# A change to a kernel

A Trainium2 kernel in Tile. Each change is traced through the code before it is run; then its result is given, and at the end why.

## The inputs

From the reference program:

~~~python
kernel_name = 'mk_cond_seq_d1_seqx_r2_b22e02'
~~~

The reference program's inputs, by name, type and shape:

~~~text
x: float32 [2, 2048, 576]
cond_1152: float32 [2, 576]
L0_cond_W_qkv: float32 [576, 1728]
L0_cond_b_qkv: float32 [1728]
L0_cond_W_proj: float32 [576, 576]
L0_cond_b_proj: float32 [576]
L0_cond_W_fc1: float32 [576, 2304]
L0_cond_b_fc1: float32 [2304]
L0_cond_W_fc2: float32 [2304, 576]
L0_cond_b_fc2: float32 [576]
L0_cond_W_ada: float32 [576, 3456]
L0_cond_b_ada: float32 [3456]
~~~

## The kernel

This version passes the check below. Parts that the changes do not touch are left out, as marked.

~~~python
import math
from contextlib import ExitStack
import concourse.bass as bass
import concourse.tile as tile
from concourse import mybir
from concourse.bass import ds, ts
from concourse.masks import make_identity
from concourse._compat import with_exitstack
F32 = mybir.dt.float32
AF = mybir.ActivationFunctionType
ALU = mybir.AluOpType
AX = mybir.AxisListType
PSUM = bass.MemoryType.PSUM
DRAM = bass.MemoryType.DRAM
P = 128
EPS = 1e-06
@with_exitstack
def dit_block_kernel(
    ctx: ExitStack,
    tc: tile.TileContext,
    x: bass.AP,
    cond: bass.AP,
# ... lines 23 to 33 left out
):
    nc = tc.nc
    B, L, C = x.shape
    H = 16
    D = C // H
    FF = w_fc1.shape[1]
    SCALE = D ** (-0.5)
    KC = (C + P - 1) // P
    KL = C - (KC - 1) * P
    CP = KC * P
    QB = 512
    NQB = L // QB
    TB = QB // P
    HA = D + 1
    NF = FF // P
    C2 = C // 2
    HALF = L // 2
    NG = HALF // (2 * P)
    def seq(ins):
        return tc.keep_in_program_order(ins)
    def rows(kc):
        return P if kc < KC - 1 else KL + 1
    def pieces(w):
        return w[0 : (KC - 1) * P].rearrange("(kc p) n -> p kc n", p=P), w[(KC - 1) * P : C]
    const = ctx.enter_context(tc.tile_pool(name="const", bufs=1))
    scratch = ctx.enter_context(tc.tile_pool(name="scratch", bufs=1, space=DRAM))
    qk_d = [scratch.tile([2 * C, L], F32, name=f"qk_d{b}") for b in range(B)]
    v_d = [scratch.tile([L, H * HA], F32, name=f"v_d{b}") for b in range(B)]
    wpr_d = [scratch.tile([C + 1, C], F32, name=f"wpr_d{b}") for b in range(B)]
    w2_d = [scratch.tile([FF, C], F32, name=f"w2_d{b}") for b in range(B)]
    gb_d = [scratch.tile([C], F32, name=f"gb_d{b}") for b in range(B)]
    NB = B * NQB
    o_d = [scratch.tile([C, QB], F32, name=f"o_d{k}") for k in range(NB)]
    sum_d = [scratch.tile([H, QB], F32, name=f"sum_d{k}") for k in range(NB)]
    rec_d = [scratch.tile([H, QB], F32, name=f"rec_d{k}") for k in range(NB)]
    m_d = [scratch.tile([P, TB], F32, name=f"m_d{u}") for u in range(NB * H)]
    ident = const.tile([P, P], F32, name="ident")
    make_identity(nc, ident)
    qscale = const.tile([P, 1], F32, name="qscale")
    nc.vector.memset(qscale, 1.0)
    nc.vector.memset(qscale[0:64, :], SCALE)
    mod = const.tile([P, 4, KC, B], F32, name="mod")
    nc.vector.memset(mod, 0.0)
    nc.vector.memset(mod[KL : KL + 1, :, KC - 1, :], 1.0)
    def stats_of(pool, src, mv, name):
        st = pool.tile([P, 2, nc.vector.BN_STATS_DIM], F32, tag="st", name=f"st_{name}", bufs=4)
        for n in range(2):
            seq(nc.vector.bn_stats(out=st[:, n, :], in_=src[:, ts(n, C2)]))
        seq(nc.vector.bn_aggr(out=mv, in_=st))
    def rstd_of(pool, mvs, name):
        n = mvs.shape[1]
        rs = pool.tile([P, TB], F32, tag="rs", name=f"rs_{name}", bufs=2)
        y = rs[:, :n]
        v = pool.tile([P, TB], F32, tag="va", name=f"va_{name}", bufs=2)[:, :n]
        t = pool.tile([P, TB], F32, tag="te", name=f"te_{name}", bufs=2)[:, :n]
        whole = lambda a: a.bitcast(mybir.dt.int32)
        seq(nc.vector.tensor_scalar_add(v, mvs[:, :, 1], EPS))
        seq(nc.vector.tensor_single_scalar(whole(t), whole(v), 1, op=ALU.arith_shift_right))
# ... lines 92 to 96 left out
        for _ in range(3):
# ... lines 98 to 100 left out
        nm = pool.tile([P, TB], F32, tag="nm", name=f"nm_{name}", bufs=2)
# ... lines 102 to 106 left out
        return rs, nm
    def modulated(dst, pt, norm, kc, b, on_act):
        sc, sh = (mod[:, 2 * norm + i, kc, b : b + 1] for i in range(2))
        if on_act:
            seq(nc.scalar.activation(dst, pt, AF.Identity, bias=sh, scale=sc))
        else:
            seq(nc.vector.tensor_scalar(dst, pt, sc, sh, op0=ALU.mult, op1=ALU.add))
    with ExitStack() as front:
        enter = front.enter_context
        ps_w = enter(tc.tile_pool(name="ps_w", bufs=3, space=PSUM))
        ps_b = enter(tc.tile_pool(name="ps_b", bufs=2, space=PSUM))
        def wide(name):
            return ps_w.tile([P, 2, 512], F32, tag="w", name=name)
        def bank(name):
            return ps_b.tile([P, 512], F32, tag="b", name=name)
        evp = enter(tc.tile_pool(name="ev", bufs=4))
        wq_p = enter(tc.tile_pool(name="wqkv", bufs=1))
        hp = enter(tc.tile_pool(name="h", bufs=2))
        lnp = enter(tc.tile_pool(name="ln", bufs=4))
        ap = enter(tc.tile_pool(name="ada", bufs=1))
        awp = enter(tc.tile_pool(name="ada_w", bufs=2))
        wgp = enter(tc.tile_pool(name="wg", bufs=3))
        c_in = ap.tile([B, CP], F32, name="c_in")
        nc.vector.memset(c_in, 0.0)
        nc.vector.memset(c_in[:, C : C + 1], 1.0)
        c_raw = ap.tile([B, C], F32, name="c_raw")
        seq(nc.sync.dma_start(out=c_raw, in_=cond))
        def load_ada(part):
            cols = ts(part, C)
            wa = awp.tile([P, KC, C], F32, tag="wa", name=f"wa_{part}")
            main, last = pieces(w_ada)
            seq(nc.sync.dma_start(out=wa[:, 0 : KC - 1, :], in_=main[:, :, cols]))
            seq(nc.sync.dma_start(out=wa[0:KL, KC - 1, :], in_=last[:, cols]))
            seq(nc.sync.dma_start(out=wa[KL : KL + 1, KC - 1, :], in_=b_ada[cols].unsqueeze(0)))
            return wa
        def queries_keys_values(b, tb):
            mvs = lnp.tile([P, TB, nc.vector.BN_AGGR_DIM], F32, tag="mv", name=f"mv_{b}_{tb}", bufs=2)
            xts, xns = [], []
            for i in range(TB):
                xt = lnp.tile([P, C], F32, tag="xt", name=f"xt_{b}_{tb}_{i}", bufs=8)
# ... lines 147 to 152 left out
            for i in range(TB):
                xn = lnp.tile([P, CP], F32, tag="xn", name=f"xn_{b}_{tb}_{i}", bufs=6)
# ... lines 155 to 163 left out
            hT = hp.tile([P, KC, QB], F32, tag="hT", name=f"hT_{b}_{tb}")
# ... lines 165 to 170 left out
            for m in range(2 * C // P):
# ... lines 172 to 182 left out
                ev = evp.tile([P, QB], F32, tag="ev", name=f"ev_{b}_{tb}_{m}")
# ... lines 184 to 191 left out
            for i in range(TB):
# ... lines 193 to 205 left out
                vt = evp.tile([P, H, HA], F32, tag="vt", name=f"vt_{b}_{t}", bufs=3)
# ... lines 207 to 219 left out
        w_in = wq_p.tile([P, KC, 3 * C], F32, name="w_in")
        main, last = pieces(w_qkv)
# ... lines 222 to 230 left out
        pt = bank("pt_c")
        for kc in range(KC):
            seq(nc.tensor.transpose(pt[:, ts(kc, B)], c_in[:, ts(kc, P)], ident[:B, :B]))
        cT = ap.tile([P, KC, B], F32, name="cT")
        seq(nc.vector.tensor_copy(cT.rearrange("p k b -> p (k b)"), pt[:, 0 : KC * B]))
        c_bc = ap.tile([P, B, KC, P], F32, name="c_bc")
# ... lines 237 to 268 left out
        def gates(part, made):
            wa = was.pop(part)
            for b in range(B):
# ... lines 272 to 283 left out
                g = ap.tile([P, C], F32, name=f"gate_{part}_{b}")
# ... lines 285 to 291 left out
        def gated(jobs):
            ws = []
            def load(i):
                src, rows_, n = jobs[i][:3]
                w = wgp.tile([P, 3, C], F32, tag="wg_in", name=f"wgi_{i}")
                seq(nc.gpsimd.dma_start(out=w[:rows_, :n, :], in_=src))
                ws.append(w)
# ... lines 299 to 302 left out
            for i, (_, rows_, n, gs, dsts) in enumerate(jobs):
                if i + 2 < len(jobs):
                    load(i + 2)
                for b in range(B):
                    wg = wgp.tile([P, 3, C], F32, tag="wg", name=f"wg_{i}_{b}")
# ... lines 308 to 316 left out
        def later():
# ... lines 318 to 329 left out
            half = [ap.tile([P, C], F32, name=f"half_{b}") for b in range(B)]
            for b in range(B):
                seq(nc.vector.tensor_scalar_mul(half[b], g2[b], 0.5))
                r = ap.tile([1, C], F32, name=f"b2_{b}")
# ... lines 334 to 375 left out
        for _ in rest:
            pass
    NU = NB * H
    with ExitStack() as main_part:
        pool = lambda name, bufs, **kw: main_part.enter_context(
            tc.tile_pool(name=name, bufs=bufs, **kw)
        )
        ps_s = pool("ps_s", 2, space=PSUM)
        ps_f = pool("ps_f", 2, space=PSUM)
# ... lines 385 to 387 left out
        np_ = pool("n", 2)
        bp = pool("blk", 2)
        mp = pool("mlp", 2)
        xp = pool("xn", 4)
        class Unit:
            def __init__(self, u):
                self.u = u
                self.blk, self.h = divmod(u, H)
                self.b, self.qb = divmod(self.blk, NQB)
                self.es = {}
            def load_keys(self):
                u, b, h = self.u, self.b, self.h
                self.kT = kp.tile([P, HALF], F32, tag="kT", name=f"kT_{u}")
                self.qT = kp.tile([P, QB], F32, tag="qT", name=f"qT_{u}")
                for i in range(2):
                    at = ds(64 * i, D)
                    seq(
                        nc.sync.dma_start(
                            out=self.kT[at, :], in_=qk_d[b][ds(C + h * D, D), ts(i, HALF)]
                        )
                    )
                    seq(
                        nc.sync.dma_start(
                            out=self.qT[at, :], in_=qk_d[b][ds(h * D, D), ts(self.qb, QB)]
                        )
                    )
            def load_values(self):
                self.v = kp.tile([P, L // P * HA + 64 - HA], F32, tag="v", name=f"v_{self.u}")
                nt = L // P * HA
                seq(nc.vector.memset(self.v[:, nt:], 0.0))
                seq(
                    nc.sync.dma_start(
                        out=self.v[:, :nt].rearrange("p (t e) -> p t e", e=HA),
                        in_=v_d[self.b].rearrange("(t p) e -> p t e", p=P)[
                            :, :, ds(self.h * HA, HA)
                        ],
                    )
                )
            def scores(self, g):
                e = ep.tile([P, 2, 2, QB], F32, tag="e", name=f"e_{self.u}_{g}")
                self.es[g] = e
                tiles = []
                for j in range(2):
                    s = ps_s.tile([P, 2, 512], F32, tag="s", name=f"s_{self.u}_{g}_{j}")
                    for i in range(2):
                        at = ds(64 * i, D)
                        for c in range(2):
                            seq(
                                nc.tensor.matmul(
                                    s[ts(c, 64), i, :],
                                    lhsT=self.kT[at, ds((2 * g + j) * P + 64 * c, 64)],
                                    rhs=self.qT[at, :],
                                    start=True,
                                    stop=True,
                                )
                            )
                    tiles.append(s)
                return tiles
            def keep(self, g, tiles):
                for j, s in enumerate(tiles):
                    seq(nc.scalar.copy(self.es[g][:, j], s))
            def maxima(self, g):
                e = self.es[g].rearrange("p j i n -> p (j i n)")
                top = lambda out, x, y: seq(nc.vector.tensor_max(out, x, y))
                if g == 0:
                    return
                if g == 1:
                    self.acc = np_.tile([P, 4 * QB], F32, tag="acc", name=f"acc_{self.u}", bufs=1)
                    top(self.acc, self.es[0].rearrange("p j i n -> p (j i n)"), e)
                    return
                a = self.acc
                if g < NG - 1:
                    top(a, a, e)
                    return
                h = 2 * QB
                top(a[:, :h], a[:, :h], a[:, h:])
                top(a[:, :QB], a[:, :QB], a[:, QB:h])
                top(a[:, h:], e[:, :h], e[:, h:])
                top(a[:, h : h + QB], a[:, h : h + QB], a[:, h + QB :])
                self.am = a[:, :QB]
                top(self.am, a[:, :QB], a[:, h : h + QB])
            def turn(self):
                self.pt = bank(f"mt_{self.u}").rearrange("p (i n) -> p i n", i=TB)
                for i in range(TB):
                    seq(
                        nc.tensor.transpose(
                            self.pt[:, i, :],
                            self.am.rearrange("p (n i) -> p i n", i=TB)[:, i, :],
                            ident,
                        )
                    )
            def across(self):
                mx = np_.tile([P, TB], F32, tag="mx", name=f"mx_{self.u}")
                seq(nc.vector.tensor_reduce(out=mx, in_=self.pt, op=ALU.max, axis=AX.X))
                seq(nc.sync.dma_start(out=m_d[self.u], in_=mx))
                self.m = np_.tile([P, QB], F32, tag="m", name=f"m_{self.u}")
                flat = m_d[self.u].rearrange("p i -> (p i)")
                seq(nc.sync.dma_start(out=self.m, in_=flat.partition_broadcast(P)))
            def less(self, g):
                e = self.es[g].rearrange("p j i n -> p (j i) n")
                m = self.m.unsqueeze(1).to_broadcast([P, 4, QB])
                seq(nc.vector.tensor_sub(e, e, m))
            def exps(self, g):
                e = self.es[g].rearrange("p j i n -> p (j i n)")
                seq(nc.scalar.activation(e, e, AF.Exp))
            def weigh(self, g):
                if g == 0:
                    self.av = ps_v.tile([P, 2, 512], F32, tag="av", name=f"av_{self.u}")
                e = self.es.pop(g)
                for j in range(2):
                    for r in range(2):
                        for i in range(2):
                            c = 2 * g + j
                            seq(
                                nc.tensor.matmul(
                                    self.av[ts(i, 64), r, :],
                                    lhsT=self.v[ts(r, 64), ds((c + i * (HALF // P)) * HA, 64)],
                                    rhs=e[ts(r, 64), j, i, :],
                                    start=(c == 0),
                                    stop=(c == HALF // P - 1),
                                )
                            )
            def take(self):
                self.up = np_.tile([P, QB], F32, tag="up", name=f"up_{self.u}", bufs=1)
                seq(nc.scalar.copy(self.up, self.av[:, 0, :]))
                seq(nc.vector.tensor_add(self.up, self.up, self.av[:, 1, :]))
            def store(self):
                o = np_.tile([P, QB], F32, tag="o", name=f"o_{self.u}", bufs=1)
                seq(nc.scalar.copy(o[:HA, :], self.up[64 : 64 + HA, :]))
                seq(nc.vector.tensor_add(o[:HA, :], o[:HA, :], self.up[:HA, :]))
                seq(nc.sync.dma_start(out=o_d[self.blk][ts(self.h, D), :], in_=o[1:HA, :]))
                seq(nc.sync.dma_start(out=sum_d[self.blk][ds(self.h, 1), :], in_=o[0:1, :]))
        NT3 = 3
        state = {"wpr": None, "turn": 0}
        flat_rows = lambda t: t.rearrange("h (a x) -> (h a) x", x=H * QB // P)
        def bank(name):
            return ps_f.tile([P, 512], F32, tag="f", name=name)
        def room(name):
            if not state["busy"]:
                state["turn"] += 1
                if state["turn"] % 3:
                    t = ps_s.tile([P, 2, 512], F32, tag="s", name=name)
                    return [t[:, n, :] for n in range(2)]
            return [bank(f"{name}_{n}") for n in range(2)]
        def load_cols(key, w, bias, lo, n):
            t = mp.tile([P, KC, 2 * P], F32, tag="w1", name=f"w1_{key}_{lo}")
            main, last = pieces(w)
            cols = ds(lo, n)
            seq(nc.gpsimd.dma_start(out=t[:, 0 : KC - 1, :n], in_=main[:, :, cols]))
            seq(nc.gpsimd.dma_start(out=t[0:KL, KC - 1, :n], in_=last[:, cols]))
            seq(
                nc.gpsimd.dma_start(out=t[KL : KL + 1, KC - 1, :n], in_=bias[cols].unsqueeze(0))
            )
            return t
        def load_square(key, src):
            if state["wpr"] is None or state["wpr"][0] != key:
                t = bp.tile([P, KC, C], F32, tag="wpr", name=f"wpr_{key}", bufs=1)
                rest, bias = src
                main = rest[0 : (KC - 1) * P].rearrange("(kc p) n -> p kc n", p=P)
                seq(nc.gpsimd.dma_start(out=t[:, 0 : KC - 1, :], in_=main))
                seq(nc.gpsimd.dma_start(out=t[0:KL, KC - 1, :], in_=rest[(KC - 1) * P : C]))
                seq(nc.gpsimd.dma_start(out=t[KL : KL + 1, KC - 1, :], in_=bias))
                state["wpr"] = (key, t)
            return state["wpr"][1]
        def load_x(key, b, qb):
            xs = []
            for i in range(TB):
                t = bp.tile([P, C], F32, tag="x2", name=f"x2_{key}_{i}", bufs=6)
                seq(nc.gpsimd.dma_start(out=t, in_=x[b, ts(qb * TB + i, P), :]))
                xs.append(t)
            return xs
        def normed(key, xs, mvs):
            xns, by = [], []
            def make(lo, hi):
                if not by:
                    by.extend(rstd_of(bp, mvs, key))
                rs, nm = by
                for i in range(lo, hi):
                    xn = xp.tile([P, CP], F32, tag="xn", name=f"xn_{key}_{i}")
                    seq(nc.vector.memset(xn[:, C:CP], 0.0))
                    seq(
                        nc.scalar.activation(
                            xn[:, 0:C], xs[i], AF.Identity,
                            bias=nm[:, i : i + 1], scale=rs[:, i : i + 1],
                        )
                    )
                    xns.append(xn)
            half = TB // 2
            return xns, [lambda: make(0, half), lambda: make(half, TB)]
        def turned(key, xns, norm, b):
            h2 = bp.tile([P, KC, QB], F32, tag="big", name=f"h_{key}")
            state["h"] = h2
            for kc in range(0, KC, 2):
                n = min(2, KC - kc)
                pt = room(f"pt_{key}_{kc}")
                for j in range(n):
                    for i in range(TB):
                        seq(
                            nc.tensor.transpose(
                                pt[j][:, ts(i, P)], xns[i][:, ts(kc + j, P)], ident
                            )
                        )
                def take(kc=kc, n=n, pt=pt):
                    for j in range(n):
                        modulated(h2[:, kc + j, :], pt[j], norm, kc + j, b, True)
                yield 0.5 * n, take
        made = {}
        def tokens(b, tb):
            key = f"q{b}_{tb}"
            xs = load_x(key, b, tb)
            mvs = bp.tile([P, TB, nc.vector.BN_AGGR_DIM], F32, tag="mv", name=f"mv_{key}")
            yield
            yield
            for i in range(0, TB, 2):
                stats_of(bp, xs[i], mvs[:, i, :], f"{key}_{i}")
                stats_of(bp, xs[i + 1], mvs[:, i + 1, :], f"{key}_{i + 1}")
                yield
            made[key], steps = normed(key, xs, mvs)
            for f in steps:
                f()
                yield
        def projections(b, tb):
            key = f"q{b}_{tb}"
            wv = load_square("v", (w_qkv[:, 2 * C :], b_qkv[2 * C :].unsqueeze(0)))
            pairs = [(m, min(2, 2 * C // P - m)) for m in range(0, 2 * C // P, 2)]
            ws = {m: load_cols(key, w_qkv, b_qkv, m * P, n * P) for m, n in pairs[:2]}
            yield from turned(key, made.pop(key), 0, b)
            hT = state["h"]
            for at, (m, n) in enumerate(pairs):
                w = ws.pop(m)
                ev = mp.tile([P, 2, QB], F32, tag="gT", name=f"ev_{key}_{m}", bufs=5)
                for j in range(n):
                    if j == 0:
                        pq = room(f"pq_{key}_{m}") if not state["busy"] else [bank(f"pq_{key}_{m}")]
                    elif len(pq) == j:
                        pq.append(bank(f"pq_{key}_{m}_{j}"))
                    for kc in range(KC):
                        seq(
                            nc.tensor.matmul(
                                pq[j],
                                lhsT=w[: rows(kc), kc, ts(j, P)],
                                rhs=hT[: rows(kc), kc, :],
                                start=(kc == 0),
                                stop=(kc == KC - 1),
                            )
                        )
                    def take(m=m, n=n, j=j, src=pq[j], ev=ev):
                        by = SCALE if m + j < C // P else qscale if m + j == C // P else 1.0
                        seq(nc.scalar.activation(ev[:, j, :], src, AF.Copy, scale=by))
                        if j == n - 1:
                            to = qk_d[b][ds(m * P, n * P), ts(tb, QB)]
                            seq(
                                nc.gpsimd.dma_start(
                                    out=to.rearrange("(j p) q -> p j q", p=P), in_=ev[:, :n, :]
                                )
                            )
                    if j == n - 1 and at + 2 < len(pairs):
                        m2, n2 = pairs[at + 2]
                        ws[m2] = load_cols(key, w_qkv, b_qkv, m2 * P, n2 * P)
                    yield 4.27, take
            for i in range(TB):
                pv = room(f"pv_{key}_{i}")
                for n in range(2):
                    for kc in range(KC):
# ... lines 652 to 660 left out
                def take(i=i, pv=pv):
                    t = mp.tile([P, 2 * QB], F32, tag="gT", name=f"vt_{key}_{i}", bufs=5)
                    vt = t[:, : H * HA].rearrange("p (n h e) -> p n h e", n=2, h=H // 2)
                    seq(nc.vector.memset(vt[:, :, :, 0:1], 1.0))
                    for n in range(2):
                        src = pv[n][:, :C2].rearrange("p (h d) -> p h d", d=D)
                        seq(nc.scalar.copy(vt[:, n, :, 1:HA], src))
                    seq(
                        nc.gpsimd.dma_start(
                            out=v_d[b][ts(tb * TB + i, P), :], in_=t[:, : H * HA]
                        )
                    )
                if i == TB - 1 and tb == NQB - 1:
                    squares(0)
                yield 4.95, take
        outs = {}
        later = []
        def flush():
            for f in later:
                f()
            later.clear()
        def squares(k):
            b = k // NQB
            return load_square(f"p{b}", (wpr_d[b][0:C], wpr_d[b][C : C + 1]))
        def gather(k):
            sums = bp.tile([P, H * QB // P], F32, tag="sums", name=f"sums_{k}")
            seq(nc.gpsimd.dma_start(out=sums, in_=flat_rows(sum_d[k])))
            oT = bp.tile([P, KC, QB], F32, tag="big", name=f"oT_{k}")
# ... lines 689 to 703 left out
            for kc in range(KC + 2):
                if kc < KC:
                    m = P if kc < KC - 1 else KL
                    r = bp.tile([P, C], F32, tag="r", name=f"r_{k}_{kc}", bufs=3)[:, :QB]
                    f = kc * P
                    while f < kc * P + m:
                        n = min(D - f % D, kc * P + m - f)
                        seq(
# ... lines 712 to 722 left out
        begun = {}
        def load_w1(k, f):
            return load_cols(f"b{k}", w_fc1, b_fc1, f * P, 2 * P)
        def begin(k):
            b, qb = divmod(k, NQB)
            oT = outs.pop(k)
            wpr = squares(k)
            x2s = load_x(f"b{k}", b, qb)
            w1s = {f: load_w1(k, f) for f in (0, 2)}
            gb = bp.tile([P, C], F32, tag="r", name=f"gb_{k}", bufs=3)
            seq(nc.gpsimd.dma_start(out=gb, in_=gb_d[b].partition_broadcast(P)))
            mvs = bp.tile([P, TB, nc.vector.BN_AGGR_DIM], F32, tag="mv", name=f"mv2_{k}")
            xns, steps = normed(f"b{k}", x2s, mvs)
            begun[k] = (x2s, w1s, xns, steps, gb)
            for i in range(TB):
                po = room(f"po_{k}_{i}")
                for n in range(2):
                    for kc in range(KC):
                        seq(
                            nc.tensor.matmul(
                                po[n][:, :C2],
                                lhsT=oT[: rows(kc), kc, ts(i, P)],
                                rhs=wpr[: rows(kc), kc, ts(n, C2)],
                                start=(kc == 0),
                                stop=(kc == KC - 1),
                            )
                        )
                def residual(i=i, po=po):
                    for n in range(2):
                        to = x2s[i][:, ts(n, C2)]
                        seq(nc.vector.tensor_add(to, po[n][:, :C2], to))
                    stats_of(bp, x2s[i], mvs[:, i, :], f"2_{k}_{i}")
                yield 4.95, residual
            if k + 1 < NB and (k + 1) // NQB != b:
                squares(k + 1)
        def block(k):
            b, qb = divmod(k, NQB)
            if k not in begun:
                yield from begin(k)
                for f in begun[k][3]:
                    yield 0.0, f
            x2s, w1s, xns, _, gb = begun.pop(k)
            extra = [
                lambda i=i: seq(nc.vector.tensor_add(x2s[i], x2s[i], gb)) for i in range(TB)
            ]
            w2m = w2_d[b].rearrange("(f p) n -> p f n", p=P)
            w2s = {}
            def load_w2(f):
                t = mp.tile([P, 2, C], F32, tag="w2", name=f"w2_{k}_{f}", bufs=NF // NT3 // 2)
                seq(nc.gpsimd.dma_start(out=t, in_=w2m[:, f : f + 2, :]))
                w2s[f] = t
            for f in range(0, NF // NT3, 2):
                load_w2(f)
            yield from turned(f"b{k}", xns, 1, b)
            h2 = state["h"]
            per = NF // NT3
            gTs = {}
            def up_to(f):
                w1 = w1s.pop(f)
                gT = mp.tile([P, 2, QB], F32, tag="gT", name=f"gT_{k}_{f}", bufs=5)
                gTs[f] = gT
                pf = [] if state["busy"] else room(f"pf_{k}_{f}")
                for j in range(2):
                    if len(pf) == j:
                        pf.append(bank(f"pf_{k}_{f}_{j}"))
                    for kc in range(KC):
                        seq(
                            nc.tensor.matmul(
                                pf[j],
                                lhsT=w1[: rows(kc), kc, ts(j, P)],
                                rhs=h2[: rows(kc), kc, :],
                                start=(kc == 0),
                                stop=(kc == KC - 1),
                            )
                        )
                    def first(j=j, src=pf[j]):
                        seq(nc.scalar.copy(gT[:, j, :], src))
                        if j == 0:
                            if extra:
                                extra.pop(0)()
                            return
                        t = mp.tile([P, 2, QB], F32, tag="th", name=f"th_{k}_{f}", bufs=1)
                        seq(nc.scalar.activation(t, gT, AF.Square, scale=0.044715**0.5))
                        seq(
                            nc.vector.scalar_tensor_tensor(
                                t, t, 1.0, gT, op0=ALU.add, op1=ALU.mult
                            )
                        )
                        def second():
                            seq(nc.scalar.activation(t, t, AF.Tanh, scale=(2.0 / math.pi) ** 0.5))
                            seq(
                                nc.vector.scalar_tensor_tensor(
                                    gT, t, 1.0, gT, op0=ALU.add, op1=ALU.mult
                                )
                            )
                        later.append(second)
                    if j == 1 and f + 4 < NF:
                        w1s[f + 4] = load_w1(k, f + 4)
                    yield 4.27, first
            def down(part):
                f0 = part * per
                for i in range(TB):
                    py = room(f"py_{k}_{part}_{i}")
                    for n in range(2):
                        for j in range(per):
                            f = f0 + j
                            seq(
                                nc.tensor.matmul(
                                    py[n][:, :C2],
                                    lhsT=gTs[f - f % 2][:, f % 2, ts(i, P)],
                                    rhs=w2s[f - f % 2][:, f % 2, ts(n, C2)],
                                    start=(j == 0),
                                    stop=(j == per - 1),
                                )
                            )
                    def add(i=i, py=py):
                        for n in range(2):
                            to = x2s[i][:, ts(n, C2)]
                            seq(nc.vector.tensor_add(to, py[n][:, :C2], to))
                        if part == NT3 - 1:
                            seq(
                                nc.gpsimd.dma_start(
                                    out=out[b, ts(qb * TB + i, P), :], in_=x2s[i]
                                )
                            )
                    if i == TB - 1:
                        for f in range(f0 + per, min(NF, f0 + 2 * per), 2):
                            load_w2(f)
                    yield 5.94, add
            for f in range(0, NF, 2):
                yield from up_to(f)
                if f and f % per == 0:
                    yield from down(f // per - 1)
            flush()
            last = down(NT3 - 1)
            yield next(last)
            yield next(last)
            steps = []
            if len(work) > 1 and work[1][2] == k + 1 and work[1][0] is None:
                yield from begin(k + 1)
                steps = list(begun[k + 1][3])
            for cost, add in last:
                def both(add=add, f=steps.pop(0) if steps else None):
                    add()
                    if f is not None:
                        f()
                yield cost, both
        units = [Unit(u) for u in range(NU)]
        AHEAD = NG + 3
        RATE = 2.66
        work = [[tokens(1, tb), projections(1, tb), None] for tb in range(NQB)]
        credit = 12.0
        state["busy"] = True
        units[0].load_keys()
        while work[0][0] is not None:
            if next(work[0][0], 0) == 0:
                work[0][0] = None
        def advance():
            for item in work[:2]:
                if item[0] is not None:
                    if next(item[0], 0) == 0:
                        item[0] = None
                    return
        def fill(floor):
            nonlocal credit
            credit = min(credit + RATE, 20.0)
            advance()
            while work and credit > floor:
                if work[0][0] is not None:
                    break
                step = next(work[0][1], None)
                if step is None:
                    work.pop(0)
                    continue
                credit -= step[0]
                return step
            return 0.0, None
        turning = None
        for G in range(-AHEAD, NU * NG + 1):
# ... lines 902 to 908 left out
            if tiles:
                units[su].keep(sg, tiles)
            cost, done = fill(-8.0 if G < 0 or g % 2 == 0 else RATE)
            lu, lg = divmod(G + 1, NG)
            if 0 <= G + 1 < NU * NG:
                units[lu].less(lg)
                units[lu].exps(lg)
            if tiles:
                units[su].maxima(sg)
                if sg == NG - 1:
                    turning = units[su]
            flush()
            if done is not None:
                done()
            if 0 <= G < NU * NG:
                units[u].weigh(g)
            if turning is not None and sg != NG - 1:
                turning.turn()
                turning.across()
                turning = None
            if 0 <= G < NU * NG and g == NG - 1:
                units[u].take()
                def store(done=units[u]):
                    done.store()
                    if done.h == H - 1:
                        k = done.blk
                        work.append([gather(k), block(k), k])
                later.append(store)
        state["busy"] = False
        while work:
# ... lines 939 to 942 left out
            _, done = fill(0.0)
            if done is not None:
                done()
_INS = [
    "x",
# ... lines 948 to 959 left out
_OUTS = [((2, 2048, 576), "float32")]
def kernel(**inputs):
# ... lines 962 to 968 left out
    for name in _INS:
        a = _np.ascontiguousarray(inputs[name])
        arrays[f"in_{name}_dram"] = a
        args.append(
            nc.dram_tensor(
# ... lines 974 to 976 left out
    for i, (shape, dtype) in enumerate(_OUTS):
        dt = _mybir.dt.from_np(_np.dtype(dtype))
        args.append(nc.dram_tensor(f"out_{i}_dram", shape, dt, kind="ExternalOutput").ap())
# ... lines 980 to 985 left out
~~~

## The check

Each version is built for the chip and then run in the instruction-level simulator with its race detector on. The run must end, and the outputs must be finite and agree with the reference within bounds. A version can fail by a data race, a semaphore race, a deadlock, NaN or inf, wrong values, a read of memory that it has not written, or a refusal by the build. The simulator fills memory that was never written with NaN and refuses most reads of bytes that still belong to an earlier tile. Tile gives a tile its slot at its first write; tiles of one tag take their slots in the order in which the code first writes them, while other ready work may be reordered; a deadlock over slots is found when the kernel is built.

## Change 1, to the kernel above

~~~diff
--- before.py
+++ after.py
@@ -447,25 +447,18 @@
                 for j, s in enumerate(tiles):
                     seq(nc.scalar.copy(self.es[g][:, j], s))
             def maxima(self, g):
-                e = self.es[g].rearrange("p j i n -> p (j i n)")
+                one, two = (self.es[g][:, j].rearrange("p i n -> p (i n)") for j in range(2))
                 top = lambda out, x, y: seq(nc.vector.tensor_max(out, x, y))
                 if g == 0:
-                    return
-                if g == 1:
-                    self.acc = np_.tile([P, 4 * QB], F32, tag="acc", name=f"acc_{self.u}", bufs=1)
-                    top(self.acc, self.es[0].rearrange("p j i n -> p (j i n)"), e)
+                    self.acc = np_.tile([P, 2 * QB], F32, tag="acc", name=f"acc_{self.u}", bufs=1)
+                    top(self.acc, one, two)
                     return
                 a = self.acc
-                if g < NG - 1:
-                    top(a, a, e)
-                    return
-                h = 2 * QB
-                top(a[:, :h], a[:, :h], a[:, h:])
-                top(a[:, :QB], a[:, :QB], a[:, QB:h])
-                top(a[:, h:], e[:, :h], e[:, h:])
-                top(a[:, h : h + QB], a[:, h : h + QB], a[:, h + QB :])
-                self.am = a[:, :QB]
-                top(self.am, a[:, :QB], a[:, h : h + QB])
+                top(a, a, one)
+                top(a, a, two)
+                if g == NG - 1:
+                    self.am = a[:, :QB]
+                    top(self.am, a[:, :QB], a[:, QB:])
             def turn(self):
                 self.pt = bank(f"mt_{self.u}").rearrange("p (i n) -> p i n", i=TB)
                 for i in range(TB):
@@ -522,13 +515,13 @@
         flat_rows = lambda t: t.rearrange("h (a x) -> (h a) x", x=H * QB // P)
         def bank(name):
             return ps_f.tile([P, 512], F32, tag="f", name=name)
-        def room(name):
+        def room(name, n=2):
             if not state["busy"]:
                 state["turn"] += 1
                 if state["turn"] % 3:
                     t = ps_s.tile([P, 2, 512], F32, tag="s", name=name)
-                    return [t[:, n, :] for n in range(2)]
-            return [bank(f"{name}_{n}") for n in range(2)]
+                    return [t[:, i, :] for i in range(2)]
+            return [bank(f"{name}_{i}") for i in range(n)]
         def load_cols(key, w, bias, lo, n):
             t = mp.tile([P, KC, 2 * P], F32, tag="w1", name=f"w1_{key}_{lo}")
             main, last = pieces(w)
@@ -552,7 +545,7 @@
         def load_x(key, b, qb):
             xs = []
             for i in range(TB):
-                t = bp.tile([P, C], F32, tag="x2", name=f"x2_{key}_{i}", bufs=6)
+                t = bp.tile([P, C], F32, tag="x2", name=f"x2_{key}_{i}", bufs=8)
                 seq(nc.gpsimd.dma_start(out=t, in_=x[b, ts(qb * TB + i, P), :]))
                 xs.append(t)
             return xs
@@ -576,21 +569,17 @@
             return xns, [lambda: make(0, half), lambda: make(half, TB)]
         def turned(key, xns, norm, b):
             h2 = bp.tile([P, KC, QB], F32, tag="big", name=f"h_{key}")
-            state["h"] = h2
-            for kc in range(0, KC, 2):
-                n = min(2, KC - kc)
-                pt = room(f"pt_{key}_{kc}")
-                for j in range(n):
-                    for i in range(TB):
-                        seq(
-                            nc.tensor.transpose(
-                                pt[j][:, ts(i, P)], xns[i][:, ts(kc + j, P)], ident
-                            )
-                        )
-                def take(kc=kc, n=n, pt=pt):
-                    for j in range(n):
-                        modulated(h2[:, kc + j, :], pt[j], norm, kc + j, b, True)
-                yield 0.5 * n, take
+            def piece(kc):
+                pt = room(f"pt_{key}_{kc}", 1)[0]
+                for i in range(TB):
+                    seq(nc.tensor.transpose(pt[:, ts(i, P)], xns[i][:, ts(kc, P)], ident))
+                return 0.5, lambda: modulated(h2[:, kc, :], pt, norm, kc, b, True)
+            return h2, [lambda kc=kc: piece(kc) for kc in range(KC)]
+        lights = []
+        ready = {}
+        def lit():
+            while lights:
+                yield lights.pop(0)()
         made = {}
         def tokens(b, tb):
             key = f"q{b}_{tb}"
@@ -611,41 +600,14 @@
             wv = load_square("v", (w_qkv[:, 2 * C :], b_qkv[2 * C :].unsqueeze(0)))
             pairs = [(m, min(2, 2 * C // P - m)) for m in range(0, 2 * C // P, 2)]
             ws = {m: load_cols(key, w_qkv, b_qkv, m * P, n * P) for m, n in pairs[:2]}
-            yield from turned(key, made.pop(key), 0, b)
-            hT = state["h"]
-            for at, (m, n) in enumerate(pairs):
-                w = ws.pop(m)
-                ev = mp.tile([P, 2, QB], F32, tag="gT", name=f"ev_{key}_{m}", bufs=5)
-                for j in range(n):
-                    if j == 0:
-                        pq = room(f"pq_{key}_{m}") if not state["busy"] else [bank(f"pq_{key}_{m}")]
-                    elif len(pq) == j:
-                        pq.append(bank(f"pq_{key}_{m}_{j}"))
-                    for kc in range(KC):
-                        seq(
-                            nc.tensor.matmul(
-                                pq[j],
-                                lhsT=w[: rows(kc), kc, ts(j, P)],
-                                rhs=hT[: rows(kc), kc, :],
-                                start=(kc == 0),
-                                stop=(kc == KC - 1),
-                            )
-                        )
-                    def take(m=m, n=n, j=j, src=pq[j], ev=ev):
-                        by = SCALE if m + j < C // P else qscale if m + j == C // P else 1.0
-                        seq(nc.scalar.activation(ev[:, j, :], src, AF.Copy, scale=by))
-                        if j == n - 1:
-                            to = qk_d[b][ds(m * P, n * P), ts(tb, QB)]
-                            seq(
-                                nc.gpsimd.dma_start(
-                                    out=to.rearrange("(j p) q -> p j q", p=P), in_=ev[:, :n, :]
-                                )
-                            )
-                    if j == n - 1 and at + 2 < len(pairs):
-                        m2, n2 = pairs[at + 2]
-                        ws[m2] = load_cols(key, w_qkv, b_qkv, m2 * P, n2 * P)
-                    yield 4.27, take
-            for i in range(TB):
+            if key not in ready:
+                ready[key] = turned(key, made.pop(key), 0, b)
+                lights.extend(ready[key][1])
+            yield from lit()
+            hT = ready.pop(key)[0]
+            def next_ready():
+                return len(work) > 1 and work[1][0] is None
+            def values(i):
                 pv = room(f"pv_{key}_{i}")
                 for n in range(2):
                     for kc in range(KC):
@@ -658,7 +620,7 @@
                                 stop=(kc == KC - 1),
                             )
                         )
-                def take(i=i, pv=pv):
+                def take():
                     t = mp.tile([P, 2 * QB], F32, tag="gT", name=f"vt_{key}_{i}", bufs=5)
                     vt = t[:, : H * HA].rearrange("p (n h e) -> p n h e", n=2, h=H // 2)
                     seq(nc.vector.memset(vt[:, :, :, 0:1], 1.0))
@@ -670,9 +632,57 @@
                             out=v_d[b][ts(tb * TB + i, P), :], in_=t[:, : H * HA]
                         )
                     )
-                if i == TB - 1 and tb == NQB - 1:
-                    squares(0)
-                yield 4.95, take
+                return 4.95, take
+            last = tb == NQB - 1
+            if last:
+                for i in range(TB):
+                    step = values(i)
+                    if i == TB - 1:
+                        squares(0)
+                    yield step
+            steps = []
+            for at, (m, n) in enumerate(pairs):
+                w = ws.pop(m)
+                ev = mp.tile([P, 2, QB], F32, tag="gT", name=f"ev_{key}_{m}", bufs=5)
+                for j in range(n):
+                    pq = room(f"pq_{key}_{m}_{j}", 1)[0]
+                    for kc in range(KC):
+                        seq(
+                            nc.tensor.matmul(
+                                pq,
+                                lhsT=w[: rows(kc), kc, ts(j, P)],
+                                rhs=hT[: rows(kc), kc, :],
+                                start=(kc == 0),
+                                stop=(kc == KC - 1),
+                            )
+                        )
+                    def take(m=m, n=n, j=j, src=pq, ev=ev, f=steps.pop(0) if steps else None):
+                        by = SCALE if m + j < C // P else qscale if m + j == C // P else 1.0
+                        seq(nc.scalar.activation(ev[:, j, :], src, AF.Copy, scale=by))
+                        if j == n - 1:
+                            to = qk_d[b][ds(m * P, n * P), ts(tb, QB)]
+                            seq(
+                                nc.gpsimd.dma_start(
+                                    out=to.rearrange("(j p) q -> p j q", p=P), in_=ev[:, :n, :]
+                                )
+                            )
+                        if f is not None:
+                            f()
+                    if j == n - 1 and at + 2 < len(pairs):
+                        m2, n2 = pairs[at + 2]
+                        ws[m2] = load_cols(key, w_qkv, b_qkv, m2 * P, n2 * P)
+                    yield 4.27, take
+                if last and at + 3 == len(pairs) and next_ready():
+                    yield from begin(0)
+                    steps = list(begun[0][1])
+            if last:
+                return
+            for i in range(TB):
+                yield values(i)
+                if i == 0 and next_ready():
+                    to = f"q{b}_{tb + 1}"
+                    ready[to] = turned(to, made.pop(to), 0, b)
+                    lights.extend(ready[to][1])
         outs = {}
         later = []
         def flush():
@@ -704,7 +714,7 @@
             for kc in range(KC + 2):
                 if kc < KC:
                     m = P if kc < KC - 1 else KL
-                    r = bp.tile([P, C], F32, tag="r", name=f"r_{k}_{kc}", bufs=3)[:, :QB]
+                    r = bp.tile([P, QB], F32, tag="r", name=f"r_{k}_{kc}", bufs=3)
                     f = kc * P
                     while f < kc * P + m:
                         n = min(D - f % D, kc * P + m - f)
@@ -728,12 +738,9 @@
             oT = outs.pop(k)
             wpr = squares(k)
             x2s = load_x(f"b{k}", b, qb)
-            w1s = {f: load_w1(k, f) for f in (0, 2)}
-            gb = bp.tile([P, C], F32, tag="r", name=f"gb_{k}", bufs=3)
-            seq(nc.gpsimd.dma_start(out=gb, in_=gb_d[b].partition_broadcast(P)))
             mvs = bp.tile([P, TB, nc.vector.BN_AGGR_DIM], F32, tag="mv", name=f"mv2_{k}")
             xns, steps = normed(f"b{k}", x2s, mvs)
-            begun[k] = (x2s, w1s, xns, steps, gb)
+            begun[k] = (x2s, steps, xns)
             for i in range(TB):
                 po = room(f"po_{k}_{i}")
                 for n in range(2):
@@ -759,12 +766,10 @@
             b, qb = divmod(k, NQB)
             if k not in begun:
                 yield from begin(k)
-                for f in begun[k][3]:
+                for f in begun[k][1]:
                     yield 0.0, f
-            x2s, w1s, xns, _, gb = begun.pop(k)
-            extra = [
-                lambda i=i: seq(nc.vector.tensor_add(x2s[i], x2s[i], gb)) for i in range(TB)
-            ]
+            x2s, _, xns = begun.pop(k)
+            w1s = {f: load_w1(k, f) for f in (0, 2)}
             w2m = w2_d[b].rearrange("(f p) n -> p f n", p=P)
             w2s = {}
             def load_w2(f):
@@ -773,32 +778,38 @@
                 w2s[f] = t
             for f in range(0, NF // NT3, 2):
                 load_w2(f)
-            yield from turned(f"b{k}", xns, 1, b)
-            h2 = state["h"]
+            if k not in ready:
+                ready[k] = turned(f"b{k}", xns, 1, b)
+                lights.extend(ready[k][1])
+            yield from lit()
+            h2 = ready.pop(k)[0]
+            gb = xp.tile([P, CP], F32, tag="xn", name=f"gb_{k}")[:, :C]
+            seq(nc.gpsimd.dma_start(out=gb, in_=gb_d[b].partition_broadcast(P)))
+            extra = [
+                lambda i=i: seq(nc.vector.tensor_add(x2s[i], x2s[i], gb)) for i in range(TB)
+            ]
             per = NF // NT3
             gTs = {}
             def up_to(f):
                 w1 = w1s.pop(f)
                 gT = mp.tile([P, 2, QB], F32, tag="gT", name=f"gT_{k}_{f}", bufs=5)
                 gTs[f] = gT
-                pf = [] if state["busy"] else room(f"pf_{k}_{f}")
                 for j in range(2):
-                    if len(pf) == j:
-                        pf.append(bank(f"pf_{k}_{f}_{j}"))
+                    pf = room(f"pf_{k}_{f}_{j}", 1)[0]
                     for kc in range(KC):
                         seq(
                             nc.tensor.matmul(
-                                pf[j],
+                                pf,
                                 lhsT=w1[: rows(kc), kc, ts(j, P)],
                                 rhs=h2[: rows(kc), kc, :],
                                 start=(kc == 0),
                                 stop=(kc == KC - 1),
                             )
                         )
-                    def first(j=j, src=pf[j]):
+                    def first(j=j, src=pf):
                         seq(nc.scalar.copy(gT[:, j, :], src))
                         if j == 0:
-                            if extra:
+                            if f and extra:
                                 extra.pop(0)()
                             return
                         t = mp.tile([P, 2, QB], F32, tag="th", name=f"th_{k}_{f}", bufs=1)
@@ -853,20 +864,21 @@
                 yield from up_to(f)
                 if f and f % per == 0:
                     yield from down(f // per - 1)
-            flush()
-            last = down(NT3 - 1)
-            yield next(last)
-            yield next(last)
             steps = []
             if len(work) > 1 and work[1][2] == k + 1 and work[1][0] is None:
                 yield from begin(k + 1)
-                steps = list(begun[k + 1][3])
-            for cost, add in last:
+                steps = list(begun[k + 1][1])
+            flush()
+            ahead = bool(steps)
+            for i, (cost, add) in enumerate(down(NT3 - 1)):
                 def both(add=add, f=steps.pop(0) if steps else None):
                     add()
                     if f is not None:
                         f()
                 yield cost, both
+                if i == 1 and ahead:
+                    ready[k + 1] = turned(f"b{k + 1}", begun[k + 1][2], 1, (k + 1) // NQB)
+                    lights.extend(ready[k + 1][1])
         units = [Unit(u) for u in range(NU)]
         AHEAD = NG + 3
         RATE = 2.66
@@ -887,7 +899,8 @@
             nonlocal credit
             credit = min(credit + RATE, 20.0)
             advance()
-            while work and credit > floor:
+            cost, dones = 0.0, []
+            while work and credit > floor and len(dones) < 2 and cost < 1.0:
                 if work[0][0] is not None:
                     break
                 step = next(work[0][1], None)
@@ -895,9 +908,9 @@
                     work.pop(0)
                     continue
                 credit -= step[0]
-                return step
-            return 0.0, None
-        turning = None
+                cost += step[0]
+                dones.append(step[1])
+            return cost, dones
         for G in range(-AHEAD, NU * NG + 1):
             u, g = divmod(G, NG)
             su, sg = divmod(G + AHEAD, NG)
@@ -908,24 +921,31 @@
             tiles = units[su].scores(sg) if su < NU else None
             if tiles:
                 units[su].keep(sg, tiles)
-            cost, done = fill(-8.0 if G < 0 or g % 2 == 0 else RATE)
+            cu, cg = divmod(G - 1 + AHEAD, NG)
+            chain = cg == NG - 1 and 0 <= cu < NU
+            cost, dones = fill(-8.0 if G < 0 or g % 2 == 0 else RATE)
+            if g % 2 and not dones:
+                for _ in range(1 if chain else 2):
+                    if lights:
+                        cost, done = lights.pop(0)()
+                        credit -= cost
+                        dones.append(done)
             lu, lg = divmod(G + 1, NG)
+            if tiles and lg == 0:
+                units[su].maxima(sg)
             if 0 <= G + 1 < NU * NG:
                 units[lu].less(lg)
                 units[lu].exps(lg)
-            if tiles:
-                units[su].maxima(sg)
-                if sg == NG - 1:
-                    turning = units[su]
-            flush()
-            if done is not None:
-                done()
             if 0 <= G < NU * NG:
                 units[u].weigh(g)
-            if turning is not None and sg != NG - 1:
-                turning.turn()
-                turning.across()
-                turning = None
+            if chain:
+                units[cu].turn()
+                units[cu].across()
+            if tiles and lg != 0:
+                units[su].maxima(sg)
+            flush()
+            for done in dones:
+                done()
             if 0 <= G < NU * NG and g == NG - 1:
                 units[u].take()
                 def store(done=units[u]):
@@ -940,8 +960,10 @@
             flush()
             while work[0][0] is not None:
                 advance()
-            _, done = fill(0.0)
-            if done is not None:
+            _, dones = fill(0.0)
+            if lights and not dones[0:1]:
+                dones.append(lights.pop(0)()[1])
+            for done in dones:
                 done()
 _INS = [
     "x",
~~~

### Trace

1. The diff, in order.
   - `maxima`: `acc` becomes [P, 2*QB] and is first written at g == 0.
   - `room(name, n)`: returns n banks of tag "f" while busy.
   - `load_x`: "x2" goes from 6 to 8 bufs.
   - `turned`: becomes a list of pieces, one bank each, with the list `lights` and the dict `ready`.
   - `projections`: on the last token block, values come before pairs, and `begin(0)` runs inside the pairs.
   - `gather`: "r" becomes [P, QB].
   - `begin`/`block`: `w1s` is loaded in `block`, and `gb` moves to tag "xn".
   - `up_to`: one bank per j, extras only from f = 2.
   - Tail of `block`: `begin(k + 1)` comes before the last `down`.
   - `fill`: up to two steps, returned as a list.
   - Main loop: `turn`/`across` now come before `dones`; `maxima` moves.

2. Sizes. The output is (2, 2048, 576), so C = 576, D = 36, HA = 37, KC = 5, KL = 64, CP = 640, TB = 4, NQB = 4, NB = 8, NU = 128, NG = 4, AHEAD = 7. The costs below take FF = 2304 (NF = 18, per = 6).

3. `maxima` values. `one` and `two` are [P, 1024] and `acc` is [P, 1024]. g = 0 takes max(one, two), g = 1..3 fold two halves each, and the last folds 1024 to 512. Every element of every e is covered, so `am` holds the same maximum.

4. Is `acc` (bufs=1) rewritten before the previous unit's `turn` reads it? sg = (G+3) % 4 and lg = (G+1) % 4. sg = 0 falls at G % 4 = 1, where lg = 2, so `maxima(0)` takes the later place, after `turn` in the same trip; `chain` is true in exactly that trip (cg = 3). For G = -7, cu = -1 and `chain` is false. The last unit turns at G = 505, inside the loop. Each e is maximised at G = 4u+g-7 and only reduced by `less` at 4u+g-1. That closes it.

5. Space. `acc` frees 4096 bytes, "x2" adds 2*2304 = 4608, "r" frees 3*256 = 768. The net is -256 bytes.

6. "x2" slots. `begin(k + 1)` now comes while all 4 of block k's tiles live: 4 + 4 = 8. This fits.

7. `gb` in "xn" (4 slots). It is first written after `yield from lit()`, so every transpose that reads this block's xns is already emitted. Its readers, the four extras, run at f = 2, 4, 6, 8, long before the next four xns are written. No cycle.

8. "big" (2 slots). During the last `down`, h of k is finished and oT of k+1 was read in `begin`, so h of k+1 finds a slot. `w1s` loads move past the previous user's loads of "w1", which is sound.

9. Are xns read before `normed` fills them? `ready[k + 1]` is made after the i == 1 yield resumes; that step costs 5.94, so `fill` returned and the `both` calls ran first. The two `yield 0.0, f` steps fill the two places of one `fill`, so no piece follows them in that call.

10. Tag "f" has 2 banks (`ps_f`, bufs 2). Formerly `done()` ran before `turning.turn()`; now the order is fill, less, exps, weigh, `units[cu].turn()`, `units[cu].across()`, maxima, flush, then `for done in dones: done()`. Question: can `fill` leave two banks unread when `turn` asks for a third through `bank(f"mt_{self.u}")`? The limit `1 if chain else 2` guards only the lights; nothing in `fill` looks at `chain`.

11. If the two banks belong to pieces, their reader is `nc.scalar.activation` in `modulated`. ScalarE's own queue before it holds exps and flush, which need nothing of this `turn`. TensorE stalls until ScalarE reads, then goes on. This is slow, but no cycle, provided `seq` orders per engine.

12. If the two banks belong to a `po` or `py` step, the readers are `nc.vector.tensor_add(to, po[n][:, :C2], to)` and its twin in `add`. On VectorE these are emitted after `across`, whose `tensor_reduce` reads `self.pt`. Then the tensor_reduce waits for turn's transposes, these wait for a bank of "f", the bank waits for the tensor_add, and that stands behind the tensor_reduce in kept program order. The Trainium skill states that VectorE's queue is strict FIFO. That is a closed cycle. A `values` step is less clear: its `take` starts with `nc.vector.memset(vt...)`, and ScalarE, which reads the banks, then fills other columns of that tile.

13. Can such a step fall on a chain trip (G % 4 = 1)? There g is odd and, from G = 1 on, the floor is RATE, so a step is then taken when credit after the addition exceeds 2.66. From 12.0 by hand: G = -7 gives 14.66, two pieces, 13.66; G = -5 takes a piece and a pair step; G = 1 takes a pair step (one bank, harmless). Values of tb 0 fall on G = 4, 6, 8, 10; of tb 1 on 27, 28, 30, 32; of tb 2 on 50 to 56, even. None is a chain trip.

14. At G = 58 a remaining piece (0.5) is followed in the same `fill` by `values(0)` of the last token block: three banks with two slots. The second pv bank waits for the piece's ScalarE read, as in step 11; no VectorE reader blocks it, and 58 % 4 = 2, so no turn follows.

15. Further on, `begin(0)` starts near G = 75, if gather is done, and goes on at even trips. Block 0's pieces fall on 88 and 89; 89 is a chain trip with two ScalarE readers, a stall only. Its `py` steps fall on 102 to 108 and 120 to 126, and the last group near 135 to 140. Block 1 reaches its last `down` near G = 200 with credit about -0.08 before the addition. If gather is done there, `po` 0 leaves about 0.29, and G = 201, a chain trip, reaches 2.95 > 2.66 and takes `po` 1: step 12's cycle. Whether gather has ended depends on yields in the lines left out, and several blocks follow with new phases of credit.

16. Remaining places. `room` not busy returns two halves of an "s" tile or n banks; callers index [0] or both as asked. The final loop's `dones` are run at once. `squares(0)` comes after the last use of `wv`, since values precede pairs there.

17. Weighing. Values, shapes, space and the moved reads hold. The one open fault is the bank request of `turn` ahead of VectorE evictions that sit behind `across`. No line prevents it; only the credit arithmetic keeps it from happening, and that comes within a few tenths of firing. The forecast is a deadlock over slots found at build, held with moderate confidence; otherwise the version should pass.

Verdict before the run: it deadlocks (chance of passing: 42 in 100).

### Result

The version deadlocked.

~~~text
DeadlockException: Deadlock detected!
Tile pv_q1_3_0_1_4395 (needed by I-4401, InstMatmult from kernel.py::615) is waiting for a slot of tag 'f' of pool 'ps_f' (bufs=2); all of that tag's slots are held by pt_q1_3_4_0_4389, pv_q1_3_0_0_4394.
If the tiles on a line above must be live at the same time, raise bufs= for their tag or give some of them another tag.
  line 1002, in kernel: with _tile.TileContext(nc) as tc:
~~~

## Trying a fix

The message: `pv_q1_3_0_1` (I-4401) wants a third bank of "f" (`bufs=2`); `pt_q1_3_4_0` and `pv_q1_3_0_0` hold both. Step 14 counts these banks but calls it a stall. The changed `fill` takes two steps while `cost < 1.0`, so after the last piece (0.5) it calls `values(0)` before the piece's `modulated` call is emitted. The pv matmuls read `hT` chunk 4, which that call writes, so the write must wait for them, the second group waits for its bank, and the bank for that call. More banks would only expose a read before the write; step 13's pair at G = -5 slips alike, as can `up_to(0)`. `fill` must stop once the last piece is pending. Step 12's order, a pending eviction behind `turn` and `across`, is the same slip and needs mending.

~~~diff
--- before.py
+++ after.py
@@ -902,5 +902,5 @@
             cost, dones = 0.0, []
             while work and credit > floor and len(dones) < 2 and cost < 1.0:
-                if work[0][0] is not None:
+                if work[0][0] is not None or (dones and not lights):
                     break
                 step = next(work[0][1], None)
@@ -939,4 +939,7 @@
             if 0 <= G < NU * NG:
                 units[u].weigh(g)
+            flush()
+            for done in dones:
+                done()
             if chain:
                 units[cu].turn()
@@ -944,7 +947,4 @@
             if tiles and lg != 0:
                 units[su].maxima(sg)
-            flush()
-            for done in dones:
-                done()
             if 0 <= G < NU * NG and g == NG - 1:
                 units[u].take()
~~~

Pieces still pair up, but nothing that reads `hT` or `h2` can join the last one, so each `fill` holds at most two banks and their readers are emitted before `turn` asks for one. `maxima` stays behind `turn`, so the single `acc` remains safe, and space is unchanged. The two 0.0 steps now take separate calls, which shifts the credit. Later blocks, never reached by the failed build, may hide another slot fault; a pass is likelier. Chance of passing: 72 in 100.

The patched version passed the check.

The pass bears out that nothing which reads the turned activations may be built while the last piece's `done()` is still pending. The first hunk was not run alone, so step 12's cycle stays unproven; the patched version was not run on a chip. That the pv matmuls read chunk 4 of `hT` rests on left-out lines. The patch cures the fault. It gives up the pairing of two 0.0 steps, and `turn` ahead of `dones`. The printed code shows no further place to mend.

## Why change 1 failed

The rule comes from the code: a step's PSUM reader is emitted only when its `done()` runs, after `fill` returns, and for a piece that reader is also the writer of a chunk that the next step multiplies. So a step that uses the turned activations must be built after the last piece's `done()` has run, which in this loop means in a later call of `fill`. The kernel before the change returned one step per `fill`, which kept this order.

On a chip. The build stops while the instructions are being ordered, so no program exists and nothing reaches a chip.

The trace in hindsight. The outcome was reached by a wrong cause.
- Step 14 found the exact pair, then closed it with "waits for the piece's ScalarE read, as in step 11", without asking what that read writes.
- Step 13's "takes a piece and a pair step" at G = -5 recounts correctly (17.98 to 13.21), but the step missed the order of the two.
- Step 15's "Block 0's pieces fall on 88 and 89" is false: one trip builds at most two pieces, so the fifth of KC = 5 falls on a later trip. There `fill` could go on from it to the first `up_to` step.
- Step 17's "moved reads hold" and "The one open fault" are therefore false.

Steps 12 and 15 decided the forecast. Step 15 rested on left-out `gather` lines and an estimated credit, and the message neither confirms nor refutes it. The patched version excludes that cycle by order: the `dones` are emitted before `turn`.

To carry over. When a scheduler that ran one step per call may now run two before their deferred evictions, check each adjacent pair: does the second read what the first's eviction writes, and do both fit the tag's slots together?
